# A change to a kernel

A Trainium2 kernel in raw Bass. Each change is traced through the code before it is run; then its result is given, and at the end why.

## The inputs

The reference program's inputs, by name, type and shape:

~~~text
x: float32 [8, 512, 256]
condB_zX: float32 [8]
condB_zY: float32 [8]
condB_zR: float32 [8]
itok_B_0_2: int32 [8]
L0_ffn_router_weight: float32 [256, 8]
L0_ffn_gate_up_proj: float32 [8, 256, 512]
L0_ffn_gate_up_proj_bias: float32 [8, 512]
L0_ffn_down_proj: float32 [8, 256, 256]
L0_ffn_down_proj_bias: float32 [8, 256]
L1_cond_W1: float32 [256, 64]
L1_cond_b1: float32 [64]
L1_cond_v: float32 [64]
L1_ffn_kernel: bfloat16 [256, 256]
L1_ffn_input_scale: float32 [1]
L1_ffn_kernel_scale: float32 [1]
L1_ffn_bias: bfloat16 [256]
~~~

## The kernel

This version passes the check below. Parts that the changes do not touch are left out, as marked.

~~~python
from contextlib import ExitStack
import concourse.bass as bass
from concourse import mybir
ALU = mybir.AluOpType
ACT = mybir.ActivationFunctionType
AX = mybir.AxisListType
F32 = mybir.dt.float32
F32R = mybir.dt.float32r
BF16 = mybir.dt.bfloat16
I32 = mybir.dt.int32
U32 = mybir.dt.uint32
P = 128
ALPHA, LIMIT = 1.702, 7.0
NEG = -1.0e30
EXPONENT_BITS = 0x7F800000
FP8_LEAST_NORMAL = 2.0 ** -6
FP8_GRID = 1.5 * 2.0 ** 20
ROW_BIG = 1.0e6
def later(n, s, k, unroll, count):
    if isinstance(n, int) and n == count - 1:
        return None
    return n + 1, (s + 1) % unroll, k + (1 if s == unroll - 1 else 0)
def straight(count, unroll, step):
    for n in range(count):
        step(n, n % unroll, n // unroll)
def ds(i, n=1):
    return bass.ds(i, n)
def wait_count(eng, semaphore, count):
    if not isinstance(count, int) or count > 0:
        eng.wait_ge(semaphore, count)
def wait_alone(eng, semaphore, count, passed, passed_count):
    eng.wait_ge(passed, passed_count)
    eng.wait_ge(semaphore, count)
def earlier(n, s, k, back, unroll):
    if isinstance(n, int) and n < back:
        return None
    return n - back, (s - back) % unroll, k + (s - back) // unroll
def adaln_ffn_kernel(nc, x, zx, zy, zr, kinds, router_w, gate_up_w, gate_up_b, down_w, down_b,
                     w1, b1, v, ffn_k, in_scale, k_scale, ffn_b, out):
    B, S, H = x.shape
    E = router_w.shape[1]
    I = down_w.shape[1]
    A = w1.shape[1]
    F = ffn_k.shape[1]
    GU = 2 * I
    TB = S // P
    NT = B * TB
    KH, KI = H // P, I // P
    assert B == E and H == I == F == 256 and TB == 4 and B % 2 == 0
    UNROLL = 8
    NB = (2 * B * S - E) // P + E
    T = B * S
    GT = 8
    YR = 4
    R = B * TB
    QS = P // R
    assert QS == 4
    x_v = x.rearrange("b (t p) h -> b p t h", p=P)
    out_v = out.rearrange("b (t p) h -> b p t h", p=P)
    gate_up_v = gate_up_w.rearrange("e (k p) f -> e p k f", p=P)
    down_v = down_w.rearrange("e (k p) h -> e p k h", p=P)
    u_rows = nc.dram_tensor("u_rows", [T, H], F32).ap()
    y_rows = nc.dram_tensor("y_rows", [2 * T, H], F32).ap()
    u_v = u_rows.rearrange("(b t p) h -> b p t h", p=P, t=TB)
    y_v = y_rows.rearrange("(c b t p) h -> c b p t h", p=P, t=TB, b=B)
    with ExitStack() as ctx:
        def sem(name):
            return ctx.enter_context(nc.semaphore(name))
        def memory(scope):
            return lambda name, shape, dt=F32: scope.enter_context(nc.sbuf_tensor(name, shape, dt))
        bank = [ctx.enter_context(nc.psum_tensor(f"bank{i}", [P, 512], F32)) for i in range(8)]
        sb = memory(ctx)
        X = sb("X", [P, NT, H])
        tok_w = sb("tok_w", [P, 2, NT])
        ident = sb("ident", [P, P])
        with ExitStack() as ab:
# ... lines 77 to 141 left out
            with ExitStack() as b_:
# ... lines 143 to 175 left out
                k_quant = sb("k_quant", [P, KH, F], BF16)
                scales = sb("scales", [P, 5])
                bias_f = sb("bias_f", [P, F], BF16)
                k_scaled = sb("k_scaled", [P, KH, F])
                k_grid = sb("k_grid", [P, KH, F])
        sb = memory(ctx)
        X_hi = sb("X_hi", [P, NT, H + 2], F32R)
        X_lo = sb("X_lo", [P, NT, H + 2], F32R)
        own_max = sb("own_max", [P, R])
        score_col = sb("score_col", [P, QS, R])
        score_row = sb("score_row", [P, P])
        from_left = sb("from_left", [P, P])
        from_right = sb("from_right", [P, P])
        around = sb("around", [P, P])
        row_max = sb("row_max", [P, P])
        reach = sb("reach", [P, R])
        reach_max = sb("reach_max", [P, 1])
        gap = sb("gap", [P, R])
        decay = sb("decay", [P, R])
        score_lhs = sb("score_lhs", [P, P], F32R)
        reach_lhs = sb("reach_lhs", [P, QS, R], F32R)
        max_rhs = sb("max_rhs", [P, P], F32R)
        decay_lhs = sb("decay_lhs", [P, R, QS, R], F32R)
        with ExitStack() as c1:
            sb = memory(c1)
            picks = sb("picks", [P, YR, 2, TB, H])
            xT = sb("xT", [P, 2, KH, S])
            hidden = sb("hidden", [A, 2, S])
        with ExitStack() as c2:
            sb = memory(c2)
            gaps_rhs = sb("gaps_rhs", [P, B, TB, P], F32R)
            probs = sb("probs", [P, S])
            probs_hi = sb("probs_hi", [P, 2, S], F32R)
            probs_lo = sb("probs_lo", [P, 2, S], F32R)
            fall = sb("fall", [P, S])
            falls = sb("falls", [P, 2, S], F32R)
            states = sb("states", [P, 2, H + 2], F32R)
            share = sb("share", [P, TB])
            norm = sb("norm", [P, 2, TB])
            pooled = sb("pooled", [P, TB, H], BF16)
            scaled = sb("scaled", [P, TB, H])
            grid = sb("grid", [P, 2, TB, H])
            lift = sb("lift", [P, 2, TB, H])
            quant = sb("quant", [P, 2, TB, H], BF16)
            quantT = sb("quantT", [P, KH, S], BF16)
            ffn = sb("ffn", [P, 2, TB, F], BF16)
            ffn_sum = sb("ffn_sum", [P, TB, F], BF16)
        pool_const = sem("pool_const")
        diff_step = sem("diff_step")
        z_loaded = sem("z_loaded")
        router_loaded = sem("router_loaded")
        z_step = sem("z_step")
        x_loaded = [sem(f"x_loaded{i}") for i in range(2)]
        w_loaded = [sem(f"w_loaded{i}") for i in range(2)]
        matrix_ready = sem("matrix_ready")
        x_hi_ready = sem("x_hi_ready")
        x_lo_ready = sem("x_lo_ready")
        flow_ready = sem("flow_ready")
        lap_ready = sem("lap_ready")
        pair_ready = sem("pair_ready")
        flow_step = sem("flow_step")
        u_ready = sem("u_ready")
        u_kept = [sem(f"u_kept{i}") for i in range(2)]
        uT_psum = sem("uT_psum")
        uT_ready = sem("uT_ready")
        logits_psum = sem("logits_psum")
        logits_ready = sem("logits_ready")
        best_step = sem("best_step")
        index_step = sem("index_step")
        top_ready = sem("top_ready")
        hi_ready = sem("hi_ready")
        gu_used = sem("gu_used")
        dn_used = sem("dn_used")
        bias_loaded = sem("bias_loaded")
        bias_step = sem("bias_step")
        bias_cleared = sem("bias_cleared")
        bias_placed = sem("bias_placed")
        route_step = sem("route_step")
        picked_ready = sem("picked_ready")
        ranks_ready = sem("ranks_ready")
        gap_ready = sem("gap_ready")
        odds_ready = sem("odds_ready")
        slots_ready = sem("slots_ready")
        is_q_ready = sem("is_q_ready")
        is_b_ready = sem("is_b_ready")
        is_b_tile = sem("is_b_tile")
        turned = sem("turned")
        experts_ready = sem("experts_ready")
        rows_loaded = [sem(f"rows_loaded{i}") for i in range(UNROLL)]
# ... lines 265 to 283 left out
        mix_step = sem("mix_step")
        mixed = sem("mixed")
        xT_psum = sem("xT_psum")
        xT_ready = sem("xT_ready")
# ... lines 288 to 291 left out
        score_psum = sem("score_psum")
        score_col_ready = sem("score_col_ready")
        score_row_psum = sem("score_row_psum")
        score_row_ready = sem("score_row_ready")
        tables = sem("tables")
        table_step = sem("table_step")
        kind_psum = sem("kind_psum")
        max_step = sem("max_step")
        own_max_ready = sem("own_max_ready")
        own_max_psum = sem("own_max_psum")
        gap_col_ready = sem("gap_col_ready")
        reach_ready = sem("reach_ready")
        max_ready = sem("max_ready")
        hi_set = sem("hi_set")
        lo_set = sem("lo_set")
        spread_ready = sem("spread_ready")
        gaps_psum = sem("gaps_psum")
        falls_psum = sem("falls_psum")
        states_psum = sem("states_psum")
        probs_hi_ready = sem("probs_hi_ready")
        probs_ready = sem("probs_ready")
        falls_ready = sem("falls_ready")
        fall_ready = sem("fall_ready")
        states_ready = sem("states_ready")
        probs_lo_ready = sem("probs_lo_ready")
        falls_lo_ready = sem("falls_lo_ready")
        states_lo_ready = sem("states_lo_ready")
        pool_psum = sem("pool_psum")
        sums_psum = sem("sums_psum")
        share_ready = sem("share_ready")
        norm_ready = sem("norm_ready")
        pooled_ready = sem("pooled_ready")
        scaled_ready = sem("scaled_ready")
        bits_ready = sem("bits_ready")
        grid_ready = sem("grid_ready")
        lifted = sem("lifted")
        quant_ready = sem("quant_ready")
        quantT_psum = sem("quantT_psum")
        quantT_ready = sem("quantT_ready")
        ffn_psum = sem("ffn_psum")
        ffn_ready = sem("ffn_ready")
        ffn_sum_ready = sem("ffn_sum_ready")
        result_ready = sem("result_ready")
        result_stored = [sem(f"result_stored{i}") for i in range(2)]
        ZX, ZY, ZR, ZRN, SLOPE = range(5)
        lap = [[bank[0], bank[1]], [bank[2], bank[3]]]
        uT_bank = [bank[4], bank[5]]
        logit_bank = bank[6][:, 0:TB * E].rearrange("p (t e) -> p t e", e=E)
        rank_bank = bank[7][:, 0:E * NT].rearrange("p (e t) -> p e t", t=NT)
        total_bank = bank[1][:, 0:E * NT].rearrange("p (e t) -> p e t", t=NT)
        turn_bank = bank[0][:, 0:2 * NB].rearrange("p (v n) -> p v n", v=2)
        W_DMAS, BIAS_DMAS, PLACE_DMAS = 2, 2, 6
        MIDDLE, FIRST, LAST, BEFORE, AFTER = range(5)
        N_CONST_A = 8
        DIFF_STEPS = 14
        N_Z = 10
        C_DMAS = 5
        GROUPS = 2 * NT // GT
        at = lambda n: (n, n % UNROLL, n // UNROLL)
        stored = lambda s: 16 * len(range(s, NB, UNROLL))
        KIND_STEPS = 2
        POOL_TABLES, DECAY_CLEAR = 9, 10
        score_bank = bank[6][:, 0:R]
        kind_bank = bank[7][:, 0:1]
        sums_bank = bank[1][:, 0:2 * TB].rearrange("p (t two) -> p t two", two=2)
        max_bank = bank[1][:, 0:R]
        diagonal = lambda q: decay_lhs[:].rearrange("p r q m -> p (r q m)")[:, q * R:q * R + (R - 1) * (QS * R + 1) + 1:QS * R + 1]
        block = ctx.enter_context(nc.Block())
        @block.sync
        def _(sp):
            for i, z in enumerate((zx, zy, zr)):
                sp.dma_start(zs[:, i, :], z.partition_broadcast(P)).then_inc(z_loaded, 16)
            sp.dma_start(router_sb[:], router_w.rearrange("(k p) e -> p k e", p=P)).then_inc(router_loaded, 16)
            sp.dma_start(raw_gb[:], gate_up_b.rearrange("e (a f) -> (e a) f", a=P // E)).then_inc(bias_loaded, 16)
            sp.dma_start(raw_db[:], down_b.rearrange("e (a f) -> (e a) f", a=P // E)).then_inc(bias_loaded, 16)
            def load(n, s, k):
                wait_count(sp, x_hi_ready, n - 1)
                sp.dma_start(X[:, ds(n * TB, TB), 0:H],
                             x_v[ds(n)].rearrange("b p t h -> (b p) t h")).then_inc(x_loaded[s], 16)
                wait_count(sp, gu_used, n - 1)
                sp.dma_start(raw_gu[:, s], gate_up_v[ds(n)].rearrange("e p k f -> (e p) k f")).then_inc(w_loaded[s], 16)
                wait_count(sp, dn_used, n - 1)
                sp.dma_start(raw_dn[:, s], down_v[ds(n)].rearrange("e p k h -> (e p) k h")).then_inc(w_loaded[s], 16)
            straight(B, 2, load)
            sp.wait_ge(bias_step, 5)
            sp.wait_ge(bias_cleared, 2)
            for half in range(2):
                for two in range(2):
                    part = E * GU // P // 2
                    sp.dma_start(gu_bias[half:half + 1, two].bitcast(F32).rearrange("r e i -> r (e i)"),
                                 flat_gb[:, half, two * part:(two + 1) * part].bitcast(F32)
                                 ).then_inc(bias_placed, 16)
                sp.dma_start(dn_bias[half:half + 1].bitcast(F32).rearrange("r e i -> r (e i)"),
                             flat_db[:, half, :].bitcast(F32)).then_inc(bias_placed, 16)
            sp.wait_ge(rowT_lo_ready, 1)
            for dst, src in ((kind_row_i[:, 0, :], kinds.rearrange("(o b) -> o b", o=1)),
                             (k_raw[:], ffn_k.rearrange("(k p) f -> p k f", p=P)),
                             (scales[:, 0:1], in_scale.partition_broadcast(P)),
                             (scales[:, 1:2], k_scale.partition_broadcast(P)),
                             (bias_f[:], ffn_b.partition_broadcast(P))):
                sp.dma_start(dst, src).then_inc(c_loaded, 16)
            for dst, src in ((w1_sb[:], w1.rearrange("(k p) a -> p k a", p=P)),
                             (b1_sb[:], b1.rearrange("(a o) -> a o", o=1)),
                             (v_sb[:], v.rearrange("(a o) -> a o", o=1))):
                sp.dma_start(dst, src).then_inc(w1_loaded, 16)
            for s in range(UNROLL):
                sp.wait_ge(outs_stored[s], stored(s))
            def load_y(n):
                s = n % YR
                for c, used in enumerate((mix_step, mixed)):
                    wait_count(sp, used, n - YR + 1)
                    sp.dma_start(picks[:, s, c],
                                 y_v[c, ds(n)].rearrange("b p t h -> (b p) t h")).then_inc(y_loaded[c][s], 16)
            for n in range(B):
                load_y(n)
        @block.gpsimd
        def _(pool):
            pool.memset(ident[:], 0.0).then_inc(pool_const, 1)
            pool.memset(diff_f, 0.0).then_inc(diff_step, 1)
            pool.memset(ones_b[:], 1.0).then_inc(pool_const, 1)
            pool.iota(column_i[:], [[1, P]], base=0, channel_multiplier=0).then_inc(pool_const, 1)
            pool.iota(slot_i[:, 2], [[NT, 2], [1, NT]], base=0, channel_multiplier=0).then_inc(pool_const, 1)
            pool.iota(row_i[:], [[0, 1]], base=0, channel_multiplier=1).then_inc(pool_const, 1)
            pool.iota(blk_i[:], [[P, NB]], base=0, channel_multiplier=0).then_inc(pool_const, 1)
            pool.wait_ge(pool_const, 6)
            pool.affine_select(out=ident[:], in_=ident[:], compare_op=ALU.not_equal, fill=1.0, base=0,
                               pattern=[[-1, P]], channel_multiplier=1).then_inc(pool_const, 1)
            pool.affine_select(out=above[:], in_=ones_b[:], compare_op=ALU.is_gt, fill=0.0, base=0,
                               pattern=[[1, P]], channel_multiplier=-1).then_inc(pool_const, 1)
            for i, (matrix, fill, base) in enumerate((
                    (MIDDLE, -2.0, 0), (MIDDLE, 1.0, 1), (MIDDLE, 1.0, -1),
                    (FIRST, -2.0, 0), (FIRST, 1.0, 1), (FIRST, 1.0, -1),
                    (LAST, -2.0, 0), (LAST, 1.0, 1), (LAST, 1.0, -1),
                    (BEFORE, 1.0, 1 - P), (AFTER, 1.0, P - 1))):
                pool.wait_ge(diff_step, i + 1)
                pool.affine_select(out=diff_f[:, matrix], in_=diff_f[:, matrix], compare_op=ALU.not_equal,
                                   fill=fill, base=base, pattern=[[-1, P]], channel_multiplier=1).then_inc(diff_step, 1)
            for i, (matrix, column_at, base) in enumerate(((FIRST, 0, -1), (LAST, P - 1, 2 - P))):
                pool.wait_ge(diff_step, DIFF_STEPS - 2 + i)
                pool.affine_select(out=diff_f[:, matrix, column_at:column_at + 1],
                                   in_=diff_f[:, matrix, column_at:column_at + 1], compare_op=ALU.not_equal,
                                   fill=2.0, base=base, pattern=[[0, 1]], channel_multiplier=1).then_inc(diff_step, 1)
            def step_a(n, s, k):
                xn = X[:, ds(n * TB, TB), :]
                pool.wait_ge(x_hi_ready, n + 1)
                pool.tensor_tensor(x_lo[:, s], xn[:, :, 0:H], x_hi[:, s].bitcast(F32),
                                   ALU.subtract).then_inc(x_lo_ready, 1)
                wait_count(pool, flow_step, 2 * n)
                pool.tensor_tensor(pair[:, :, 1:H - 1], xn[:, :, 0:H - 2], xn[:, :, 2:H],
                                   ALU.add).then_inc(pair_ready, 1)
                pool.tensor_tensor(pair[:, :, 0:H:H - 1], xn[:, :, 1:H - 1:H - 3], xn[:, :, 1:H - 1:H - 3],
                                   ALU.add).then_inc(pair_ready, 1)
                pool.wait_ge(hi_ready, 2 * n + 2)
                pool.tensor_tensor(dn_lo[:, ds(n)].rearrange("p e k h -> p (e k) h"), raw_dn[:, s],
                                   dn_hi[:, ds(n)].bitcast(F32).rearrange("p e k h -> p (e k) h"),
                                   ALU.subtract).then_inc(dn_used, 1)
            straight(B, 2, step_a)
            for g in range(GROUPS):
                pool.wait_ge(is_b_ready, 2 * g + 1)
                wait_count(pool, turned, g - 1)
                pool.tensor_tensor(is_b_of[:, g % 2, :, 1, :], is_b[:, g % 2],
                                   tile_no[:, g * GT:(g + 1) * GT].unsqueeze(2).broadcast_to([P, GT, NB]),
                                   ALU.mult).then_inc(is_b_tile, 1)
            pool.wait_ge(slots_ready, 2)
            for s in range(2):
                pool.wait_ge(u_kept[s], 16 * (B // 2))
            AHEAD = 8
            for n in range(NB + AHEAD):
                if n < NB:
                    s = n % UNROLL
                    wait_count(pool, rowT_psum, n - UNROLL + 1)
                    pool.indirect_dma_start(
                        out=rows[:, s, :], out_offset=None, in_=u_rows,
                        in_offset=bass.IndirectOffsetOnAxis(ap=slot_src[:, n:n + 1], axis=0),
                    ).then_inc(rows_loaded[s], 16)
                m = n - AHEAD
                if n == 24:
                    pool.memset(zeros[:], 0.0).then_inc(tables, 1)
                    pool.memset(ones_f[:], 1.0).then_inc(tables, 1)
                    pool.iota(counts_i[:], [[P, TB]], base=1, channel_multiplier=1).then_inc(tables, 1)
                    pool.iota(row_no[:, 0:1], [[0, 1]], base=0, channel_multiplier=1).then_inc(tables, 1)
                    pool.iota(col_no[:, 0, :], [[1, R]], base=0, channel_multiplier=0).then_inc(tables, 1)
                    pool.wait_ge(tables, 5)
                    for i, (op, sign) in enumerate(((ALU.is_ge, 1), (ALU.is_ge, -1), (ALU.not_equal, 1))):
                            pool.affine_select(out=masks[:, i], in_=zeros[:], compare_op=op, fill=NEG,
                                           base=0, pattern=[[sign, P]], channel_multiplier=-sign).then_inc(tables, 1)
                    pool.affine_select(out=ident_b[:], in_=zeros[:], compare_op=ALU.not_equal, fill=1.0, base=0,
                                       pattern=[[-1, P]], channel_multiplier=1).then_inc(tables, 1)
                if m >= 0:
                    pool.wait_ge(outs_ready, m + 1)
                    pool.indirect_dma_start(
                        out=y_rows, out_offset=bass.IndirectOffsetOnAxis(ap=slot_dst[:, m:m + 1], axis=0),
                        in_=outs[:, m % UNROLL, :], in_offset=None, bounds_check=2 * T - 1,
                        oob_is_err=False).then_inc(outs_stored[m % UNROLL], 16)
            for s in range(UNROLL):
                pool.wait_ge(outs_stored[s], stored(s))
            pool.memset(X_hi[:, :, H:H + 2].bitcast(F32), 1.0).then_inc(ends_set, 1)
            pool.memset(X_lo[:, :, H:H + 2].bitcast(F32), 0.0).then_inc(ends_set, 1)
            pool.memset(decay_lhs[:].rearrange("p r q m -> p (r q m)").bitcast(F32), 0.0).then_inc(tables, 1)
            def x_low(n):
                pool.wait_ge(X_hi_ready, n + 1)
                pool.tensor_tensor(X_lo[:, n * TB:(n + 1) * TB, 0:H], X[:, n * TB:(n + 1) * TB, 0:H],
                                   X_hi[:, n * TB:(n + 1) * TB, 0:H].bitcast(F32), ALU.subtract).then_inc(X_lo_ready, 1)
            for n in range(B):
                x_low(n)
            def spread_gaps(n):
                pool.tensor_tensor(gaps_rhs[:, n], max_rhs[:].bitcast(F32).unsqueeze(1).broadcast_to([P, TB, P]),
                                   spread[:, 0, n * TB:(n + 1) * TB].bitcast(F32).unsqueeze(2).broadcast_to([P, TB, P]),
                                   ALU.mult).then_inc(spread_ready, 1)
            def quantized(n):
                s = n % 2
                pool.wait_ge(lifted, n + 1)
                wait_count(pool, quantT_psum, n - 1)
                pool.tensor_tensor(quant[:, s], lift[:, s], grid[:, s], ALU.subtract).then_inc(quant_ready, 1)
            def add_up(n):
                s = n % 2
                pool.wait_ge(ffn_sum_ready, n + 1)
                pool.tensor_tensor(X[:, n * TB:(n + 1) * TB, 0:H], X[:, n * TB:(n + 1) * TB, 0:H], ffn_sum[:],
                                   ALU.add).then_inc(result_ready, 1)
            def store(n):
                pool.wait_ge(result_ready, n + 1)
                pool.dma_start(out_v[n], X[:, n * TB:(n + 1) * TB, 0:H]).then_inc(result_stored[n % 2], 16)
            pool.wait_ge(lo_set, 4)
            for n in range(B):
                spread_gaps(n)
            for n in range(B + 2):
                if 1 <= n <= B:
                    quantized(n - 1)
                if n >= 2:
                    add_up(n - 2)
                    store(n - 2)
            for s in range(2):
                pool.wait_ge(result_stored[s], 16 * (B // 2))
        @block.scalar
        def _(a):
            def step_a(n, s, k):
                after, last = later(n, s, k, 2, B), earlier(n, s, k, 1, 2)
                if after is not None:
                    x_rounded(*after)
                if last is not None:
                    keep(*last)
                weights_rounded(n, s, k)
                if last is not None:
                    transposed(*last)
                if after is not None:
                    flow_begun(*after)
            def x_rounded(n, s, k):
                a.wait_ge(x_loaded[s], 16 * (k + 1))
                wait_count(a, lap_ready, 2 * (n - 1))
                a.activation(x_hi[:, s], X[:, ds(n * TB, TB), 0:H], ACT.Copy).then_inc(x_hi_ready, 1)
            def flow_begun(n, s, k):
                if not (isinstance(n, int) and n < 2):
                    a.wait_ge(u_kept[s], 16 * k)
                    a.wait_ge(uT_psum, 2 * n - 2)
                a.activation(flow[:, s], X[:, ds(n * TB, TB), 0:H], ACT.Identity, scale=zs[:, ZRN, ds(n)],
                             bias=zs[:, SLOPE, ds(n)]).then_inc(flow_ready, 1)
            def weights_rounded(n, s, k):
                a.wait_ge(w_loaded[s], 16 * W_DMAS * (k + 1))
                a.activation(gu_hi[:, ds(n)].rearrange("p e k (two i) -> p (e k) two i", two=2),
                             raw_gu[:, s].rearrange("p k (i two) -> p k two i", two=2), ACT.Copy).then_inc(hi_ready, 1)
                a.activation(dn_hi[:, ds(n)].rearrange("p e k h -> p (e k) h"), raw_dn[:, s],
                             ACT.Copy).then_inc(hi_ready, 1)
            def keep(n, s, k):
                a.wait_ge(u_ready, n + 1)
                a.dma_start(u_v[ds(n)].rearrange("b p t h -> (b p) t h"), flow[:, s]).then_inc(u_kept[s], 16)
            def transposed(n, s, k):
                wait_count(a, logits_psum, n)
                for half in range(KH):
                    a.wait_ge(uT_psum, 2 * n + half + 1)
                    a.activation(uT[:, half], uT_bank[half][:], ACT.Copy).then_inc(uT_ready, 1)
            a.wait_ge(z_step, 3)
            x_rounded(0, 0, 0)
            flow_begun(0, 0, 0)
# ... lines 565 to 570 left out
            def rows_rounded(n, s, k):
                d = s % 2
                a.wait_ge(rowT_psum, n + 1)
                a.activation(rowT_hi[:, d], bank[2 + d][:, 0:KH * P].rearrange("p (k n) -> p k n", k=KH),
                             ACT.Copy).then_inc(rowT_hi_ready, 1)
            def step_b(n, s, k):
                if (last := earlier(n, s, k, 2, UNROLL)) is not None:
                    transposed_act(*last)
                if (after := later(n, s, k, UNROLL, NB)) is not None:
                    rows_rounded(*after)
                if (last := earlier(n, s, k, 3, UNROLL)) is not None:
                    finish_down(*last)
                activate(n, s, k)
            def activate(n, s, k):
                a.wait_ge(gate_ready, n + 1)
                a.activation(tanh[:, s % 2], gate[:, s % 2], ACT.Tanh, scale=ALPHA).then_inc(tanh_ready, 1)
            def transposed_act(n, s, k):
                a.wait_ge(actT_psum, n + 1)
                a.activation(actT_hi[:, s % 2],
                             bank[4 + s % 2][:, 0:KI * P].rearrange("p (k n) -> p k n", k=KI),
                             ACT.Copy).then_inc(actT_hi_ready, 1)
            def finish_down(n, s, k):
                a.wait_ge(down_psum, n + 1)
                if not (isinstance(n, int) and n < UNROLL):
                    a.wait_ge(outs_stored[s], 16 * k)
                a.activation(outs[:, s, :], bank[6 + s % 2][:, 0:H], ACT.Copy).then_inc(outs_ready, 1)
# ... lines 597 to 604 left out
            def scores_of(n):
                s = n % 2
                a.wait_ge(mixed, n + 1)
                a.activation(X_hi[:, n * TB:(n + 1) * TB, 0:H], X[:, n * TB:(n + 1) * TB, 0:H],
                             ACT.Copy).then_inc(X_hi_ready, 1)
                for half in range(KH):
                    a.wait_ge(xT_psum, 2 * n + half + 1)
                    wait_count(a, hidden_psum, n - 1)
                    a.activation(xT[:, s, half], bank[2 * s + half][:], ACT.Copy).then_inc(xT_ready, 1)
                if n >= 1:
                    hide(n - 1)
            def hide(n):
                s = n % 2
                a.wait_ge(hidden_psum, n + 1)
                wait_count(a, score_psum, n - 1)
                a.activation(hidden[:, s], bank[4 + s][0:A, :], ACT.Tanh, bias=b1_sb[:, 0:1]).then_inc(hidden_ready, 1)
# ... lines 621 to 623 left out
            a.wait_ge(score_psum, B)
            a.activation(score_col[:], score_bank.unsqueeze(1).broadcast_to([P, QS, R]),
                         ACT.Copy).then_inc(score_col_ready, 1)
            a.wait_ge(score_row_psum, 1)
# ... lines 628 to 635 left out
            a.wait_ge(reach_ready, 1)
            a.activation(reach_lhs[0:2 * R], reach[0:2 * R].unsqueeze(1).broadcast_to([2 * R, QS, R]),
                         ACT.Copy).then_inc(hi_set, 1)
            a.wait_ge(max_ready, 1)
# ... lines 640 to 653 left out
            def pool_out(n):
                a.wait_ge(norm_ready, n + 1)
                wait_count(a, scaled_ready, n)
                for j in range(TB):
                    a.wait_ge(pool_psum, TB * n + j + 1)
                    a.activation(pooled[:, j, :], bank[3 + j % 2][:, 0:H], ACT.Copy,
                                 scale=norm[:, n % 2, j:j + 1]).then_inc(pooled_ready, 1)
                a.wait_ge(pooled_ready, TB * (n + 1))
                wait_count(a, lifted, n)
                a.activation(scaled[:], pooled[:], ACT.Copy, scale=scales[:, 3:4]).then_inc(scaled_ready, 1)
            def turned_quant(n):
                a.wait_ge(quantT_psum, n + 1)
                wait_count(a, ffn_psum, 2 * n)
                a.activation(quantT[:], bank[5][:].bitcast(BF16).rearrange("p (k n) -> p k n", k=KH),
                             ACT.Copy).then_inc(quantT_ready, 1)
            def ffn_out(n):
                wait_count(a, ffn_sum_ready, n - 1)
                for g in range(2):
                    a.wait_ge(ffn_psum, 2 * n + g + 1)
                    a.activation(ffn[:, n % 2, 2 * g:2 * g + 2, :], bank[6 + g][:].rearrange("p (t f) -> p t f", f=F),
                                 ACT.Copy, scale=scales[:, 2:3]).then_inc(ffn_ready, 1)
            exponents(0)
# ... lines 676 to 685 left out
        def _(pe):
# ... lines 687 to 705 left out
            def u_transposed(n, s, k):
                pe.wait_ge(u_ready, n + 1)
                wait_count(pe, uT_ready, 2 * n)
                for half in range(KH):
                    for t in range(TB):
                        mm = pe.transpose(uT_bank[half][:, t * P:(t + 1) * P],
                                          flow[:, s, t, half * P:(half + 1) * P], ident[:])
                    mm.then_inc(uT_psum, 1)
            def route(n, s, k):
                wait_count(pe, logits_ready, n)
                pe.wait_ge(uT_ready, 2 * n + 2)
                for t in range(TB):
                    for half in range(KH):
                        mm = pe.matmul(logit_bank[:, t, :], uT[:, half, t * P:(t + 1) * P], router_sb[:, half, :],
                                       start=(half == 0), stop=(half == KH - 1))
                mm.then_inc(logits_psum, 1)
# ... lines 722 to 739 left out
            def rows_transposed(n, s, k):
                pe.wait_ge(rows_loaded[s], 16 * (k + 1))
                for half in range(KH):
                    mm = pe.transpose(bank[2 + s % 2][:, half * P:(half + 1) * P],
                                      rows[:, s, half * P:(half + 1) * P], ident[:])
                mm.then_inc(rowT_psum, 1)
            def split_product(acc, hi, lo, w_hi, w_lo, bias, expert, parts):
                pe.matmul(acc, ones2[:], bias, start=True, stop=False)
                for part in range(parts):
                    for left, right in ((hi, w_hi), (lo, w_hi), (hi, w_lo)):
                        mm = pe.matmul(acc, left[:, part, :],
                                       right[:, ds(expert), part, :].rearrange("p e f -> p (e f)"),
                                       start=False, stop=(part == parts - 1 and right is w_lo))
                return mm
            def gate_up(n, s, k, expert):
                d = s % 2
                pe.wait_ge(rowT_lo_ready, n + 1)
                split_product(bank[d][:], rowT_hi[:, d], rowT_lo[:, d], gu_hi, gu_lo,
                              gu_bias[:, :, ds(expert), :].rearrange("r two e i -> r two (e i)"), expert, KH).then_inc(gu_psum, 1)
            def act_transposed(n, s, k):
                d = s % 2
                pe.wait_ge(act_ready, n + 1)
                for half in range(KI):
                    mm = pe.transpose(bank[4 + d][:, half * P:(half + 1) * P],
                                      act[:, d, half * P:(half + 1) * P], ident[:])
                mm.then_inc(actT_psum, 1)
            def down(n, s, k, expert):
                d = s % 2
                pe.wait_ge(actT_lo_ready, n + 1)
                split_product(bank[6 + d][:, 0:H], actT_hi[:, d], actT_lo[:, d], dn_hi, dn_lo,
                              dn_bias[:, ds(expert), :].rearrange("r e h -> r (e h)"), expert, KI).then_inc(down_psum, 1)
            def expert_of(n):
                return pe.value_load(block_expert[0:1, ds(n)], min_val=0, max_val=E - 1)
            experts = {}
            def step_b(n, s, k):
                expert = experts[s] = expert_of(n)
                if (last := earlier(n, s, k, 3, UNROLL)) is not None:
                    down(*last, experts[s - 3] if s >= 3 else expert_of(last[0]))
                if (last := earlier(n, s, k, 2, UNROLL)) is not None:
                    act_transposed(*last)
                if (after := later(n, s, k, UNROLL, NB)) is not None:
                    rows_transposed(*after)
                gate_up(n, s, k, expert)
# ... lines 783 to 792 left out
            def x_transposed(n):
                s = n % 2
                wait_count(pe, xT_ready, 2 * (n - 1))
                pe.wait_ge(mixed, n + 1)
                for half in range(KH):
                    for t in range(TB):
                        mm = pe.transpose(bank[2 * s + half][:, t * P:(t + 1) * P],
                                          X[:, n * TB + t, half * P:(half + 1) * P], ident[:])
                    mm.then_inc(xT_psum, 1)
            def hide(n):
                s = n % 2
                wait_count(pe, hidden_ready, n)
                pe.wait_ge(xT_ready, 2 * n + 2)
                for half in range(KH):
                    mm = pe.matmul(bank[4 + s][0:A, :], w1_sb[:, half, :], xT[:, s, half, :],
                                   start=(half == 0), stop=(half == KH - 1))
                mm.then_inc(hidden_psum, 1)
            def score(n):
                pe.wait_ge(hidden_ready, n + 1)
                for t in range(TB):
                    mm = pe.matmul(score_bank[:, n * TB + t:n * TB + t + 1], hidden[:, n % 2, t * P:(t + 1) * P],
                                   v_sb[:], start=True, stop=True)
                mm.then_inc(score_psum, 1)
# ... lines 816 to 833 left out
            def exponents(n, kind):
# ... lines 835 to 837 left out
                pe.matmul(bank[0][:].rearrange("p (t n) -> p t n", n=P), ident_b[:],
                          masks[:, ds(kind), :].broadcast_to([P, TB, P]), start=False, stop=True).then_inc(gaps_psum, 1)
                wait_count(pe, fall_ready, n)
                wait_count(pe, share_ready, n - 1)
# ... lines 842 to 869 left out
            def quant_transposed(n):
                pe.wait_ge(quant_ready, n + 1)
                wait_count(pe, quantT_ready, n)
                qT = bank[5][:].bitcast(BF16)
                for half in range(KH):
                    for t in range(TB):
                        mm = pe.transpose(qT[:, half * S + t * P:half * S + (t + 1) * P],
                                          quant[:, n % 2, t, half * P:(half + 1) * P], ident_b[:])
                mm.then_inc(quantT_psum, 1)
            def feed_forward(n):
                pe.wait_ge(quantT_ready, n + 1)
                wait_count(pe, ffn_ready, 2 * n)
                for t in range(TB):
                    for half in range(KH):
                        mm = pe.matmul(bank[6 + t // 2][:, (t % 2) * F:(t % 2 + 1) * F],
                                       quantT[:, half, t * P:(t + 1) * P], k_quant[:, half, :],
                                       start=(half == 0), stop=(half == KH - 1))
                    if t % 2:
                        mm.then_inc(ffn_psum, 1)
            def kind_of(n):
                return pe.value_load(kind_row_i[0:1, 1, n:n + 1], min_val=0, max_val=2)
# ... lines 891 to 905 left out
        def _(dve):
# ... lines 907 to 934 left out
            dve.tensor_tensor(flat_db[:, 1, :], raw_db[:], flat_db[:, 0, :].bitcast(F32),
                              ALU.subtract).then_inc(bias_step, 1)
            dve.wait_ge(bias_step, 4)
            dve.tensor_tensor(flat(1), mixed_gb, flat(0).bitcast(F32), ALU.subtract).then_inc(bias_step, 1)
            def step_a(n, s, k):
                u = flow[:, s]
# ... lines 941 to 954 left out
                dve.tensor_tensor(gu_lo[:, ds(n)].rearrange("p e k (two i) -> p (e k) two i", two=2),
                                  raw_gu[:, s].rearrange("p k (i two) -> p k two i", two=2),
                                  gu_hi[:, ds(n)].bitcast(F32).rearrange("p e k (two i) -> p (e k) two i", two=2),
                                  ALU.subtract).then_inc(gu_used, 1)
                if (last := earlier(n, s, k, 2, 2)) is not None:
                    best_two(*last)
# ... lines 961 to 978 left out
            def then(instruction):
                done[0] += 1
                instruction.then_inc(route_step, 1)
                dve.wait_ge(route_step, done[0])
# ... lines 983 to 985 left out
            dve.memset(follow[:, :, 1:NT], 1.0)
            dve.tensor_tensor(odds[:, 0], top[:, :, 1], top[:, :, 0], ALU.subtract).then_inc(gap_ready, 1)
            for c in range(2):
                op = dve.tensor_tensor(pick[:, c], expert_f[:].unsqueeze(2).broadcast_to([P, E, NT]),
                                       top_i[:, :, c].unsqueeze(1).broadcast_to([P, E, NT]), ALU.is_equal)
            then(op)
            dve.tensor_tensor(picked, pick[:, 0], pick[:, 1], ALU.add).then_inc(picked_ready, 1)
# ... lines 993 to 996 left out
            COUNT, PADDED, END, FILLED, ONE = range(5)
# ... lines 998 to 1004 left out
            then(dve.tensor_tensor_scan(ends_of(END), ends_of(ONE), ends_of(PADDED), 0.0, ALU.mult, ALU.add))
            then(dve.tensor_tensor(ends_of(PADDED), ends_of(END), ends_of(PADDED), ALU.subtract))
            then(dve.tensor_tensor(ends_of(FILLED), ends_of(PADDED), ends_of(COUNT), ALU.add))
            then(dve.tensor_tensor(upto, upto, totals, ALU.subtract))
            then(dve.tensor_tensor(upto, upto, rank_bank, ALU.add))
            then(dve.tensor_tensor(upto, upto, ends_of(PADDED).unsqueeze(2).broadcast_to([P, E, NT]),
                                   ALU.add))
            for c in range(2):
# ... lines 1013 to 1025 left out
            for g in range(GROUPS):
                d, tiles = g % 2, slice(g * GT, (g + 1) * GT)
                wait_count(dve, turned, g - 1)
                dve.tensor_tensor(is_b[:, d], column[:, 0:NB].unsqueeze(1).broadcast_to([P, GT, NB]),
                                  b_all[:, tiles].unsqueeze(2).broadcast_to([P, GT, NB]),
                                  ALU.is_equal).then_inc(is_b_ready, 1)
                dve.tensor_tensor(is_q[:, d], column[:].unsqueeze(1).broadcast_to([P, GT, P]),
                                  q_all[:, tiles].unsqueeze(2).broadcast_to([P, GT, P]),
                                  ALU.is_equal).then_inc(is_q_ready, 1)
                dve.wait_ge(is_b_ready, 2 * g + 1)
                dve.tensor_scalar(is_b_of[:, d, :, 0, :], is_b[:, d], row_one[:, 0:1], None,
                                  ALU.mult).then_inc(is_b_ready, 1)
            then(dve.tensor_tensor(blk_past, blk_f[:].unsqueeze(2).broadcast_to([1, NB, E]),
                                   ends[0:1, END, :].unsqueeze(1).broadcast_to([1, NB, E]), ALU.is_ge))
            then(dve.tensor_reduce(blk_e[:], blk_past, AX.X, ALU.add))
            dve.tensor_scalar(block_expert[:], blk_e[:], float(E - 1), None, ALU.min).then_inc(experts_ready, 1)
            NUMBER, OUTSIDE, SECOND, ROW = range(4)
# ... lines 1043 to 1059 left out
            def rows_low(n, s, k):
                d = s % 2
                dve.wait_ge(rowT_hi_ready, n + 1)
                dve.tensor_tensor(rowT_lo[:, d], bank[2 + d][:, 0:KH * P].rearrange("p (k n) -> p k n", k=KH),
                                  rowT_hi[:, d].bitcast(F32), ALU.subtract).then_inc(rowT_lo_ready, 1)
            def step_b(n, s, k):
                if (last := earlier(n, s, k, 2, UNROLL)) is not None:
                    act_low(*last)
                if (after := later(n, s, k, UNROLL, NB)) is not None:
                    rows_low(*after)
                if (last := earlier(n, s, k, 1, UNROLL)) is not None:
                    activated(*last)
                clip(n, s, k)
                tables_beside(n)
            def clip(n, s, k):
                d = s % 2
                dve.wait_ge(gu_psum, n + 1)
                dve.tensor_scalar(gate[:, d], bank[d][:, 0:I], LIMIT, 0.5, ALU.min,
                                  ALU.mult).then_inc(gate_ready, 1)
                dve.tensor_scalar(up[:, d], bank[d][:, I:GU], LIMIT + 1.0, 1.0 - LIMIT, ALU.min,
                                  ALU.max).then_inc(up_ready, 1)
                dve.wait_ge(up_ready, n + 1)
                dve.tensor_tensor(glu[:, d], gate[:, d], up[:, d], ALU.mult).then_inc(glu_ready, 1)
            def activated(n, s, k):
                d = s % 2
                dve.wait_ge(tanh_ready, n + 1)
                dve.wait_ge(glu_ready, n + 1)
                dve.scalar_tensor_tensor(out=act[:, d], in0=tanh[:, d], scalar=1.0, in1=glu[:, d],
                                         op0=ALU.add, op1=ALU.mult).then_inc(act_ready, 1)
            def act_low(n, s, k):
                d = s % 2
                dve.wait_ge(actT_hi_ready, n + 1)
                dve.tensor_tensor(actT_lo[:, d], bank[4 + d][:, 0:KI * P].rearrange("p (k n) -> p k n", k=KI),
                                  actT_hi[:, d].bitcast(F32), ALU.subtract).then_inc(actT_lo_ready, 1)
            tdone = [0]
            def table(instruction):
                tdone[0] += 1
                instruction.then_inc(table_step, 1)
                dve.wait_ge(table_step, tdone[0])
            COLUMN, COLUMN_BATCH, ELSE, BELOW, ABOVE, OWN = range(6)
            ROW, ROW_BATCH, KIND, PREFIX, POSTFIX, CLOZE, ONLY_POST, ONLY_PRE = range(8)
            def tables_beside(n):
                if n == 20:
                    dve.wait_ge(c_loaded, 16 * C_DMAS)
                    dve.memset(one[:], 1.0)
                    table(dve.tensor_copy(kind_row[:, 0, :], kind_row_i[:, 0, :]))
                    table(dve.tensor_copy(kind_rep[:], kind_row[:, 0, :].unsqueeze(1).unsqueeze(3).broadcast_to([1, QS, B, TB])))
                    assert tdone[0] == KIND_STEPS
                if n == 22:
                    dve.tensor_scalar(kind_row[:, 1, :], kind_row[:, 0, :], 0.0, -2.0, ALU.is_equal, ALU.mult)
                    table(dve.tensor_scalar(kind_row[:, 2, :], kind_row[:, 0, :], 1.0, None, ALU.is_equal))
                    table(dve.tensor_tensor(kind_row[:, 1, :], kind_row[:, 1, :], kind_row[:, 2, :], ALU.subtract))
                if n == 24:
                    table(dve.tensor_scalar(kind_row_i[:, 1, :], kind_row[:, 1, :], 2.0, None, ALU.add))
# ... lines 1114 to 1124 left out
                if n == 34:
                    table(dve.tensor_tensor(k_quant[:], k_scaled[:], k_grid[:], ALU.subtract))
                if n == 40:
                    dve.wait_ge(tables, POOL_TABLES)
# ... lines 1129 to 1167 left out
            def mix_of(n):
                s = n % YR
                for c in range(2):
                    dve.wait_ge(y_loaded[c][s], 16 * (n // YR + 1))
                    for t in range(TB):
                        op = dve.scalar_tensor_tensor(out=X[:, n * TB + t, 0:H], in0=picks[:, s, c, t, :],
                                                      scalar=tok_w[:, c, n * TB + t:n * TB + t + 1],
                                                      in1=X[:, n * TB + t, 0:H], op0=ALU.mult, op1=ALU.add)
                    if c == 0:
                        op.then_inc(mix_step, 1)
                        dve.wait_ge(mix_step, n + 1)
                op.then_inc(mixed, 1)
            mix_of(0)
            dve.wait_ge(ends_set, 2)
# ... lines 1182 to 1187 left out
            def stat(instruction):
                mdone[0] += 1
                instruction.then_inc(max_step, 1)
                dve.wait_ge(max_step, mdone[0])
            dve.wait_ge(score_row_ready, 1)
            LOWEST = -3.0e38
# ... lines 1194 to 1205 left out
            dve.wait_ge(own_max_psum, 1)
            dve.tensor_tensor(gap[:], score_col[:, 0], max_bank, ALU.subtract).then_inc(gap_col_ready, 1)
            dve.tensor_tensor(reach[:], max_bank, crossing[:], ALU.add).then_inc(reach_ready, 1)
            dve.wait_ge(reach_ready, 1)
            stat(dve.tensor_reduce(reach_max[:], reach[:], AX.X, ALU.max))
            dve.tensor_scalar(row_max[:], row_max[:], reach_max[:, 0:1], -1.0, ALU.max, ALU.mult).then_inc(max_ready, 1)
            dve.wait_ge(hi_set, 5)
            dve.wait_ge(max_ready, 1)
            dve.tensor_tensor(score_lhs[R:2 * R], score_row[R:2 * R], score_lhs[R:2 * R].bitcast(F32),
                              ALU.subtract).then_inc(lo_set, 1)
            dve.tensor_tensor(reach_lhs[R:2 * R], reach[R:2 * R].unsqueeze(1).broadcast_to([R, QS, R]),
                              reach_lhs[R:2 * R].bitcast(F32), ALU.subtract).then_inc(lo_set, 1)
            dve.tensor_tensor(max_rhs[3 * R:P], row_max[3 * R:P], max_rhs[3 * R:P].bitcast(F32),
                              ALU.subtract).then_inc(lo_set, 1)
            dve.tensor_tensor(diagonal(QS - 1), decay[:], diagonal(0).bitcast(F32), ALU.subtract).then_inc(lo_set, 1)
            def lows(n):
                s = n % 2
                dve.wait_ge(probs_ready, n + 1)
                dve.wait_ge(probs_hi_ready, n + 1)
                dve.tensor_tensor(probs_lo[:, s], probs[:], probs_hi[:, s].bitcast(F32),
                                  ALU.subtract).then_inc(probs_lo_ready, 1)
                dve.wait_ge(falls_ready, n + 1)
                dve.wait_ge(fall_ready, n + 1)
                dve.tensor_tensor(falls[R:2 * R, s], fall[R:2 * R], falls[R:2 * R, s].bitcast(F32),
                                  ALU.subtract).then_inc(falls_lo_ready, 1)
                dve.wait_ge(states_ready, n + 1)
                dve.tensor_tensor(states[2 * R:3 * R, s], bank[2][2 * R:3 * R, 0:H + 2],
                                  states[2 * R:3 * R, s].bitcast(F32), ALU.subtract).then_inc(states_lo_ready, 1)
            def norms(n):
                kind = dve.value_load(kind_row_i[0:1, 1, n:n + 1], min_val=0, max_val=2)
                dve.wait_ge(sums_psum, n + 1)
                dve.reciprocal(share[:], sums_bank[:, :, 0]).then_inc(share_ready, 1)
                dve.wait_ge(share_ready, n + 1)
                wait_count(dve, pooled_ready, TB * (n - 1))
                dve.tensor_tensor(norm[:, n % 2], share[:], counts[:, ds(kind), :].rearrange("p k t -> p (k t)"),
                                  ALU.mult).then_inc(norm_ready, 1)
            def rounding(n):
                s = n % 2
                dve.wait_ge(scaled_ready, n + 1)
                wait_count(dve, quant_ready, n - 1)
                dve.tensor_scalar(grid[:, s].bitcast(I32), scaled[:].bitcast(I32), EXPONENT_BITS, None,
                                  ALU.bitwise_and).then_inc(bits_ready, 1)
                dve.wait_ge(bits_ready, n + 1)
                dve.tensor_scalar(grid[:, s], grid[:, s], FP8_LEAST_NORMAL, FP8_GRID, ALU.max,
                                  ALU.mult).then_inc(grid_ready, 1)
                dve.wait_ge(grid_ready, n + 1)
                dve.tensor_tensor(lift[:, s], scaled[:], grid[:, s], ALU.add).then_inc(lifted, 1)
            def add_bias(n):
                dve.wait_ge(ffn_ready, 2 * n + 2)
                wait_count(dve, result_ready, n)
                dve.tensor_tensor(ffn_sum[:], ffn[:, n % 2], bias_f[:].unsqueeze(1).broadcast_to([P, TB, F]),
                                  ALU.add).then_inc(ffn_sum_ready, 1)
            lows(0)
            for n in range(B + 2):
                if 1 <= n <= B:
                    rounding(n - 1)
                if n < B:
                    norms(n)
                if n + 1 < B:
                    lows(n + 1)
                if n >= 2:
                    add_bias(n - 2)
_INS = ["x", "condB_zX", "condB_zY", "condB_zR", "itok_B_0_2", "L0_ffn_router_weight", "L0_ffn_gate_up_proj",
        "L0_ffn_gate_up_proj_bias", "L0_ffn_down_proj", "L0_ffn_down_proj_bias", "L1_cond_W1", "L1_cond_b1",
        "L1_cond_v", "L1_ffn_kernel", "L1_ffn_input_scale", "L1_ffn_kernel_scale", "L1_ffn_bias"]
def kernel(**inputs):
    import numpy as np
    import concourse.bacc as bacc
    from concourse.bass_utils import run_bass_kernel_spmd
    nc = bacc.Bacc("TRN2", target_bir_lowering=False, num_devices=1)
    arrays, args = {}, []
    for name in _INS:
        a = np.ascontiguousarray(inputs[name])
        arrays[f"in_{name}"] = a
        args.append(nc.dram_tensor(f"in_{name}", a.shape, mybir.dt.from_np(a.dtype), kind="ExternalInput").ap())
    args.append(nc.dram_tensor("out_0", inputs["x"].shape, F32, kind="ExternalOutput").ap())
    adaln_ffn_kernel(nc, *args)
    r = run_bass_kernel_spmd(nc, [arrays], core_ids=[0])
    return r.results[0]["out_0"]
~~~

## The check

Each version is built for the chip and then run in the instruction-level simulator with its race detector on. The run must end, and the outputs must be finite and agree with the reference within bounds. A version can fail by a data race, a semaphore race, a deadlock, NaN or inf, wrong values, a read of memory that it has not written, or a refusal by the build. The simulator fills memory that was never written with NaN and refuses most reads of bytes that still belong to an earlier tile. The race detector takes semaphore waits and drains, with what follows from them, as order. Queue order serves between TensorE's matmuls and transposes, except in the row-tile case below; on another engine it does not order a compute instruction's write after an earlier compute instruction's read, whatever the distance. It also counts as data races, when nothing orders them, two engines on one PSUM bank and 32-partition quadrant, reads included; two matmuls from different row tiles of one tiling mode into one bank and quadrant; and two Pool instructions in which different Q7 cores both read or both write the same 16 partitions, the cores being counted from each operand's start partition. A wait on an engine's compute instruction covers its earlier compute instructions. Most reads of SBUF or PSUM bytes last written under another tensor's name are refused, padding included.

## Change 1, to the kernel above

~~~diff
--- before.py
+++ after.py
@@ -215,11 +215,11 @@
             pooled = sb("pooled", [P, TB, H], BF16)
             scaled = sb("scaled", [P, TB, H])
             grid = sb("grid", [P, 2, TB, H])
-            lift = sb("lift", [P, 2, TB, H])
+            lift = sb("lift", [P, TB, H])
             quant = sb("quant", [P, 2, TB, H], BF16)
             quantT = sb("quantT", [P, KH, S], BF16)
             ffn = sb("ffn", [P, 2, TB, F], BF16)
-            ffn_sum = sb("ffn_sum", [P, TB, F], BF16)
+            ffn_sum = sb("ffn_sum", [P, 2, TB, F], BF16)
         pool_const = sem("pool_const")
         diff_step = sem("diff_step")
         z_loaded = sem("z_loaded")
@@ -331,7 +331,7 @@
         ffn_psum = sem("ffn_psum")
         ffn_ready = sem("ffn_ready")
         ffn_sum_ready = sem("ffn_sum_ready")
-        result_ready = sem("result_ready")
+        begun = [sem(f"begun{i}") for i in range(B)]
         result_stored = [sem(f"result_stored{i}") for i in range(2)]
         ZX, ZY, ZR, ZRN, SLOPE = range(5)
         lap = [[bank[0], bank[1]], [bank[2], bank[3]]]
@@ -404,6 +404,9 @@
                                  y_v[c, ds(n)].rearrange("b p t h -> (b p) t h")).then_inc(y_loaded[c][s], 16)
             for n in range(B):
                 load_y(n)
+            for n in range(B):
+                sp.wait_ge(mixed, n + 1)
+                sp.dma_start(out_v[n], X[:, n * TB:(n + 1) * TB, 0:H]).then_inc(begun[n], 16)
         @block.gpsimd
         def _(pool):
             pool.memset(ident[:], 0.0).then_inc(pool_const, 1)
@@ -498,28 +501,15 @@
                 pool.tensor_tensor(gaps_rhs[:, n], max_rhs[:].bitcast(F32).unsqueeze(1).broadcast_to([P, TB, P]),
                                    spread[:, 0, n * TB:(n + 1) * TB].bitcast(F32).unsqueeze(2).broadcast_to([P, TB, P]),
                                    ALU.mult).then_inc(spread_ready, 1)
-            def quantized(n):
-                s = n % 2
-                pool.wait_ge(lifted, n + 1)
-                wait_count(pool, quantT_psum, n - 1)
-                pool.tensor_tensor(quant[:, s], lift[:, s], grid[:, s], ALU.subtract).then_inc(quant_ready, 1)
             def add_up(n):
-                s = n % 2
                 pool.wait_ge(ffn_sum_ready, n + 1)
-                pool.tensor_tensor(X[:, n * TB:(n + 1) * TB, 0:H], X[:, n * TB:(n + 1) * TB, 0:H], ffn_sum[:],
-                                   ALU.add).then_inc(result_ready, 1)
-            def store(n):
-                pool.wait_ge(result_ready, n + 1)
-                pool.dma_start(out_v[n], X[:, n * TB:(n + 1) * TB, 0:H]).then_inc(result_stored[n % 2], 16)
+                pool.wait_ge(begun[n], 16)
+                pool.dma_start(out_v[n], ffn_sum[:, n % 2], accum_op=ALU.add).then_inc(result_stored[n % 2], 16)
             pool.wait_ge(lo_set, 4)
             for n in range(B):
                 spread_gaps(n)
-            for n in range(B + 2):
-                if 1 <= n <= B:
-                    quantized(n - 1)
-                if n >= 2:
-                    add_up(n - 2)
-                    store(n - 2)
+            for n in range(B):
+                add_up(n)
             for s in range(2):
                 pool.wait_ge(result_stored[s], 16 * (B // 2))
         @block.scalar
@@ -1249,11 +1239,15 @@
                 dve.tensor_scalar(grid[:, s], grid[:, s], FP8_LEAST_NORMAL, FP8_GRID, ALU.max,
                                   ALU.mult).then_inc(grid_ready, 1)
                 dve.wait_ge(grid_ready, n + 1)
-                dve.tensor_tensor(lift[:, s], scaled[:], grid[:, s], ALU.add).then_inc(lifted, 1)
+                dve.tensor_tensor(lift[:], scaled[:], grid[:, s], ALU.add).then_inc(lifted, 1)
+                dve.wait_ge(lifted, n + 1)
+                wait_count(dve, quantT_psum, n - 1)
+                dve.tensor_tensor(quant[:, s], lift[:], grid[:, s], ALU.subtract).then_inc(quant_ready, 1)
             def add_bias(n):
                 dve.wait_ge(ffn_ready, 2 * n + 2)
-                wait_count(dve, result_ready, n)
-                dve.tensor_tensor(ffn_sum[:], ffn[:, n % 2], bias_f[:].unsqueeze(1).broadcast_to([P, TB, F]),
+                if n >= 2:
+                    dve.wait_ge(result_stored[n % 2], 16 * (n // 2))
+                dve.tensor_tensor(ffn_sum[:, n % 2], ffn[:, n % 2], bias_f[:].unsqueeze(1).broadcast_to([P, TB, F]),
                                   ALU.add).then_inc(ffn_sum_ready, 1)
             lows(0)
             for n in range(B + 2):
~~~

### Trace

1. The diff, hunk by hunk.
   - Allocation: `lift` goes from [P, 2, TB, H] to [P, TB, H] and `ffn_sum` from [P, TB, F] to [P, 2, TB, F]. `quant`, `quantT` and `ffn` move.
   - Semaphores: `result_ready` is dropped and `begun`, B of them, is added.
   - Sync queue: after the `load_y` loop, B new DMAs copy `X` to `out_v[n]` and increment `begun[n]`.
   - Pool: `quantized` goes. `add_up` becomes an accumulating DMA from `ffn_sum[:, n % 2]` into `out_v[n]`, incrementing `result_stored[n % 2]`. `store` goes, and the loop becomes `range(B)`.
   - Vector `rounding`: `lift` loses its index, and a wait on `lifted`, a wait on `quantT_psum` and the subtract into `quant` are added.
   - Vector `add_bias`: the wait on `result_ready` becomes one on `result_stored[n % 2]`, and the write goes to `ffn_sum[:, n % 2]`.

2. Sizes. QS = P // R = 4 gives R = 32, and TB = 4 gives B = 8. `lift` shrinks from 8192 to 4096 bytes per partition and `ffn_sum` grows from 2048 to 4096. The c2 scope shrinks by 2048 bytes, so its top cannot reach anything new, such as `k_quant` or `bias_f`, which are still read in this phase. Seven semaphores are added net; the printed list plus its short omitted part stays below the 256 on the core, of which some are reserved.

3. Moved bytes. From the start of c2, `gaps_rhs` through `states` end near 34832, `pooled` starts near 34880, `scaled` near 36928, `grid` near 41024 and `lift` near 49216. The new `lift` ends near 53312, `quant` near 57408, `quantT` near 59456, `ffn` near 63552 and `ffn_sum` near 67648. The c1 scope (`picks` 32768, `xT` 8192, `hidden` 4096) ends at 45056, so every moved buffer lies above it, over old phase-A or phase-B bytes. Can a phase-B access still be open there? Pool waits for every `outs_stored` before its `ends_set` memsets, and the vector queue runs `dve.wait_ge(ends_set, 2)` long before `rounding(0)`. The last expert output follows the last PE and scalar work of phase B. Later scalar writes of `quantT` and `ffn` follow vector work through `quant_ready`. Each moved buffer is written under its own name before its first read: `quant` by `rounding`, `quantT` by `turned_quant`, `ffn` by `ffn_out`, `ffn_sum` by `add_bias`.

4. The first copy into `out`. `sp.wait_ge(mixed, n + 1)` precedes the read of `X[:, n * TB:(n + 1) * TB, 0:H]`. `mixed` is attached to the last operation of `mix_of(n)`, and a wait on an engine's compute instruction covers its earlier compute instructions, so all eight products for batch n are in. For n = 0 the value is 1, for n = 7 it is 8. Is `X` written afterwards? The only printed later writer was the old `add_up`, which is removed; the other printed users (`x_low`, `scores_of`, `x_transposed`) read. Shapes are [128, 4, 256] on both sides, both F32, so this hardware queue casts nothing.

5. Does the SP loop block anything? It stands after all `load_y` calls, whose waits are on `mix_step` and `mixed`. With those loads issued, `mix_of(0..7)` can finish, and nothing that `mixed` needs comes from the new DMAs. No cycle starts here.

6. The accumulate. `pool.wait_ge(begun[n], 16)` is met only by the one SP DMA on that semaphore; at 16 all of it has landed. The Trainium skill's DMA page warns that an accumulate reads its destination and writes later, with nothing holding the bytes, and asks for the earlier DMA's semaphore: that is this wait. Different n name different rows of `out`, and within one DMA each element is named once. So DRAM has no open pair.

7. Is this DMA legal? The source is BF16 and the destination F32, with accumulation. The same page gives both cast and accumulate to the GpSimd queue only, and this one is issued from `pool`. The Trainium skill does not say that the two exclude each other in one DMA, nor that they combine; a refusal there remains a small risk. Numerically the sum is X in F32 plus a BF16 value widened to F32, the same operands as the removed `tensor_tensor`.

8. `ffn_sum` ring. `add_bias(n)` for n = 0, 1 writes fresh halves. At n = 2 it waits `result_stored[0] >= 16`, the DMA of n = 0; at n = 3 `result_stored[1] >= 16`; at n = 7 `result_stored[1] >= 48`, DMAs 1, 3 and 5. Could a later DMA's partial increments fill the count? DMA n is issued only after `ffn_sum_ready >= n + 1`, which `add_bias(n)` raises after its wait, so one DMA at most is in flight per semaphore at that wait. The final Pool waits want 64 on each, four DMAs each. The counts agree.

9. `lift` with one copy. `rounding(n)` writes `lift`, waits `lifted >= n + 1`, then reads it. Next trip: may `rounding(1)` overwrite while the subtract of trip 0 still reads? `wait_count(dve, quant_ready, n - 1)` is zero at n = 1 and does not cover it. But `rounding(1)` then does `dve.wait_ge(bits_ready, 2)`, raised by a vector instruction issued after that subtract, and a wait on an engine's compute instruction covers its earlier compute instructions. `grid_ready` repeats it. For a middle trip n = 4, `bits_ready >= 5` covers the subtract of trip 3. The suspicion closes on the `bits_ready` wait.

10. `grid` and `scaled`. `grid[:, s]` at n = 2 is rewritten after `quant_ready >= 1`, which is the subtract of trip 0, its last reader. `scaled` is reused by the scalar queue after `wait_count(a, lifted, n)`; the moved subtract does not read `scaled`, so this still covers its last reader.

11. `quant` ring and the new vector wait. At n = 2, `quantT_psum >= 1` means the transposes of n = 0 have finished with that half. PE reads after `quant_ready >= n + 1`, now raised by the vector queue; all increments of that semaphore come from one engine. Operand legality: `lift` and `grid` are SBUF F32 starting at partition 0, the output BF16 in SBUF. The port pair shared with Pool costs time only.

12. Deadlock by that wait? In vector trip n, `add_bias(n - 2)` waits `ffn_ready >= 2n - 2`, which already needs `feed_forward(n - 2)` and so `quantT_psum >= n - 1`. `rounding(n)` comes one trip later, at trip n + 1. Its wait is therefore met on arrival: at n = 2, `add_bias(0)` has passed. The PE loop body is left out, but this argument does not need it.

13. `add_bias(n)` waiting for the store. Pool reaches the DMA of n - 2 after `ffn_sum_ready >= n - 1`, already raised, and `begun[n - 2]`, which needs only `mixed`. The gap product of `spread_gaps` precedes the loop and waits only for `lo_set`. The removed Pool waits on `lifted` and `quantT_psum` went with the subtract they guarded.

14. Weighing. No data race, semaphore race or cycle is left standing. The riskiest new access is the accumulate into `out_v[n]`, closed by `pool.wait_ge(begun[n], 16)`; the single `lift` is closed by `dve.wait_ge(bits_ready, n + 1)`. The residue is whether a casting accumulate is accepted and computed in F32. The forecast is a pass.

Verdict before the run: it passes the check (chance of passing: 86 in 100).

### Result

The version passed the check. It also gave the right result on a Trainium2 chip.

## Why change 1 passed

A near version failed with a semaphore race:

~~~text
SemaphoreRace: Pool (I-927) waits for semaphore $235 begun0 >= 16, which can be met by SP (I-150) (incremented it to 16) and also by SP (I-162) (incremented it to 64): on hardware the wait may pass after either.
~~~

From that version to this one:

~~~diff
--- before.py
+++ after.py
@@ -216,5 +216,5 @@
             scaled = sb("scaled", [P, TB, H])
             grid = sb("grid", [P, 2, TB, H])
-            lift = sb("lift", [P, 2, TB, H])
+            lift = sb("lift", [P, TB, H])
             quant = sb("quant", [P, 2, TB, H], BF16)
             quantT = sb("quantT", [P, KH, S], BF16)
@@ -332,5 +332,5 @@
         ffn_ready = sem("ffn_ready")
         ffn_sum_ready = sem("ffn_sum_ready")
-        begun = [sem(f"begun{i}") for i in range(2)]
+        begun = [sem(f"begun{i}") for i in range(B)]
         result_stored = [sem(f"result_stored{i}") for i in range(2)]
         ZX, ZY, ZR, ZRN, SLOPE = range(5)
@@ -407,5 +407,5 @@
             for n in range(B):
                 sp.wait_ge(mixed, n + 1)
-                sp.dma_start(out_v[n], X[:, n * TB:(n + 1) * TB, 0:H]).then_inc(begun[n % 2], 16)
+                sp.dma_start(out_v[n], X[:, n * TB:(n + 1) * TB, 0:H]).then_inc(begun[n], 16)
         @block.gpsimd
         def _(pool):
@@ -504,5 +504,5 @@
             def add_up(n):
                 pool.wait_ge(ffn_sum_ready, n + 1)
-                pool.wait_ge(begun[n % 2], 16 * (n // 2 + 1))
+                pool.wait_ge(begun[n], 16)
                 pool.dma_start(out_v[n], ffn_sum[:, n % 2], accum_op=ALU.add).then_inc(result_stored[n % 2], 16)
             pool.wait_ge(lo_set, 4)
@@ -1240,8 +1240,8 @@
                                   ALU.mult).then_inc(grid_ready, 1)
                 dve.wait_ge(grid_ready, n + 1)
-                dve.tensor_tensor(lift[:, s], scaled[:], grid[:, s], ALU.add).then_inc(lifted, 1)
+                dve.tensor_tensor(lift[:], scaled[:], grid[:, s], ALU.add).then_inc(lifted, 1)
                 dve.wait_ge(lifted, n + 1)
                 wait_count(dve, quantT_psum, n - 1)
-                dve.tensor_tensor(quant[:, s], lift[:, s], grid[:, s], ALU.subtract).then_inc(quant_ready, 1)
+                dve.tensor_tensor(quant[:, s], lift[:], grid[:, s], ALU.subtract).then_inc(quant_ready, 1)
             def add_bias(n):
                 dve.wait_ge(ffn_ready, 2 * n + 2)
~~~

The place most likely to break is the handover of `out_v[n]` from SP to Pool. SP copies `X` into it, and Pool then adds `ffn_sum[:, n % 2]` with `accum_op=ALU.add`, which reads and rewrites the same DRAM rows. What keeps it right is `pool.wait_ge(begun[n], 16)` on a semaphore that exactly one DMA increments, `.then_inc(begun[n], 16)`.

The near version used two semaphores, `begun[n % 2]`, with the wait `16 * (n // 2 + 1)`. SP waits only for `mixed` between its copies, never for an earlier copy to land, so the four copies of one parity can be in flight together. Their increments then mix: the message says that `begun0 >= 16` can be met by I-150 and also by I-162, which brought it to 64. I-162 is likely the last copy of that parity. The Trainium skill's DMA page states the rule: a DMA's 16 is the sum of separate engine completions, so two in flight on one semaphore can fill a count before the first has landed; one semaphore per in-flight slot is needed. The accumulate could then read rows not yet copied.

`result_stored` still has two members, but there `add_bias` waits for DMA n - 2 before DMA n can be issued.

The trace in hindsight. The forecast was right. Step 6 decided it: "met only by the one SP DMA on that semaphore" is what the near version lacked. Step 8 made the matching test for `result_stored`, and its 16, 48 and final 64 recount correctly.

Step 12 holds. In the vector loop `rounding(n - 1)` precedes `add_bias(n - 2)`, so `rounding(2)` runs in trip 3 after `add_bias(0)` of trip 2; its example is right. Its count is right too: `add_bias(n - 2)` waits for 2(n - 2) + 2 = 2n - 2.

The run settles step 7's doubt: the casting accumulate is accepted and right on the chip.

To carry over. When a compute add and store become a plain DMA followed by an accumulating DMA, check that the wait between them is on a semaphore that no DMA outside its count can raise before the counted ones have landed. Two alternating semaphores serve only where each DMA outside a wait's count is kept back until the counted ones have landed.
